# A change to a kernel

A Trainium2 kernel in Tile. Each change is traced through the code before it is run; then its result is given, and at the end why.

## The inputs

The reference program's inputs, by name, type and shape:

~~~text
x: float32 [1250, 512]
src: int32 [41250]
dst: int32 [41250]
L0_gnn_W1: float32 [512, 1024]
L0_gnn_att_src1: float32 [8, 128]
L0_gnn_att_dst1: float32 [8, 128]
L0_gnn_b1: float32 [1024]
L0_gnn_W2: float32 [1024, 512]
L0_gnn_att_src2: float32 [8, 64]
L0_gnn_att_dst2: float32 [8, 64]
L0_gnn_b2: float32 [512]
L1_gnn_Wq: float32 [2, 512, 512]
L1_gnn_bq: float32 [2, 512]
L1_gnn_Wk: float32 [2, 512, 512]
L1_gnn_Wv: float32 [2, 512, 512]
L1_gnn_Wo: float32 [2, 512, 512]
L1_gnn_bo: float32 [2, 512]
L1_gnn_W1: float32 [2, 256, 512]
L1_gnn_b1: float32 [2, 256]
L1_gnn_W2: float32 [2, 512, 256]
L1_gnn_b2: float32 [2, 512]
L1_gnn_g1: float32 [2, 512]
L1_gnn_beta1: float32 [2, 512]
L1_gnn_g2: float32 [2, 512]
L1_gnn_beta2: float32 [2, 512]
L1_gnn_ln_g: float32 [512]
L1_gnn_ln_b: float32 [512]
~~~

## The kernel

This version passes the check below. Parts that the changes do not touch are left out, as marked.

~~~python
import math
from contextlib import ExitStack
import concourse.bass as bass
import concourse.tile as tile
from concourse import mybir
from concourse._compat import with_exitstack
from concourse.masks import make_identity
F32 = mybir.dt.float32
F32R = mybir.dt.float32r
BF = mybir.dt.bfloat16
FP16 = mybir.dt.float16
I32 = mybir.dt.int32
AF = mybir.ActivationFunctionType
OP = mybir.AluOpType
AX = mybir.AxisListType
PSUM = bass.MemoryType.PSUM
DRAM = bass.MemoryType.DRAM
N = 1250
P = 125
NT = 10
D = 512
E = 41250
H = 8
NCK = 323
BIG = 1e30
PCS = ((0, 512), (512, 1024), (1024, 1250))
W = 25
NW = N // W
B = 5
SL = N // B
def band(k):
    lo, hi = [], []
    for n in (k * W, (k + 1) * W):
        p = n / N
        m, sd = 33.0 * n, math.sqrt(40000.0 * p * (1 - p))
        lo.append(m - 4.0 * sd - 4)
        hi.append(m + 4.0 * sd + 4)
    return max(0, int(lo[0] // 128)), min(NCK, int(-(-hi[1] // 128)))
def dap(t, off, ap):
    return bass.AP(tensor=t.tensor, offset=t.offset + off, ap=ap)
class Engines:
# ... lines 42 to 49 stand in the diff
        def __getattr__(self, name):
            f = getattr(self.engine, name)
            def call(*a, **k):
                i = f(*a, **k)
                if self.owner.pin:
                    self.owner.tc.keep_in_program_order(i)
                return i
            return call
@with_exitstack
def gnn(ctx: ExitStack, tc: tile.TileContext, x, xT, esrc, edst, W1, W1T, A1b, b1r, W2, W2T, A2b, b2r,
        WqT, WkT, WvT, WoT, F1T, F2T, vec, lnr, out):
    nc = tc.nc
    def sb(name, side=None):
        kw = {} if side is None else {"side": side}
        return tc.tile_pool(name=name, bufs=1, reuse_waits="tile", **kw)
    def psp(name):
        return tc.tile_pool(name=name, bufs=1, space=PSUM, reuse_waits="tile")
    eng = Engines(tc)
    const = ctx.enter_context(tc.tile_pool(name="const", bufs=1))
    dram = ctx.enter_context(tc.tile_pool(name="dram", bufs=1, space=DRAM))
    Cd = dram.tile([N * N], F32, name="Cd")
    Ld = dram.tile([N * N], F32, name="Ld")
    ad = [dram.tile([16 * N], F32, name=f"ad{i}") for i in range(2)]
    x1d = dram.tile([N, D], F32, name="x1d")
    xtd = dram.tile([4, 128, N], F32, name="xtd")
    LTd = dram.tile([5, P, NT, 2 * P], F32, name="LTd")
    Dd = dram.tile([NT * P * P], F32, name="Dd")
    qkd = [[[dram.tile([128, N], F32, name=f"{n}{i}{m}") for m in range(4)] for n in ("qh", "ql", "kh", "kl")] for i in range(2)]
    eng.scalar.preload_act_table_set("natural_log_exp_and_others")
    ident = const.tile([128, 128], F32, name="ident")
    make_identity(nc, ident)
    identr = const.tile([128, 128], F32R, name="identr")
    eng.vector.tensor_copy(identr, ident)
    ones = const.tile([128, 1], F32, name="ones")
    eng.vector.memset(ones, 1.0)
    eps18 = const.tile([128, 1], F32, name="eps18")
    eng.vector.memset(eps18, 1e-18)
    eps16 = const.tile([128, 1], F32, name="eps16")
    eng.vector.memset(eps16, 1e-16)
    ones64 = const.tile([P, 64], F32, name="ones64")
    eng.vector.memset(ones64, 1.0)
    eps5 = const.tile([128, 1], F32, name="eps5")
    eng.vector.memset(eps5, 1e-5)
    big = const.tile([128, 1], F32, name="big")
    eng.vector.memset(big, BIG)
    sel = const.tile([4, 128], F32R, name="sel")
    selr = const.tile([4, 128], F32, name="selr")
    selq = const.tile([4, 128], F32, name="selq")
    nc.gpsimd.iota(selr.rearrange("p (a b) -> p a b", a=2), pattern=[[1, 2], [0, 64]], base=0,
                   channel_multiplier=-1, allow_small_or_imprecise_dtypes=True)
    eng.vector.scalar_tensor_tensor(selq, selr, 2.0, selr, op0=OP.add, op1=OP.mult)
    eng.vector.tensor_scalar(sel, selq, 0.0, None, op0=OP.is_equal)
    vecs = const.tile([128, vec.shape[1]], F32, name="vecs")
    def vcol(name, l, m):
        o = {"bq": 0, "bo": 8, "f2": 16, "g1": 24, "e1": 32, "g2": 40, "e2": 48, "f1": 56}[name]
        w = 2 if name == "f1" else 4
        return vecs[:, o + l * w + m:o + l * w + m + 1]
    def split(hi, lo, src, scale=None, part=None):
        if part != 1:
            i = eng.scalar.activation(hi, src, AF.Copy, scale=1.0 if scale is None else scale)
        if part == 0:
            return i
        if scale is None:
            return eng.vector.tensor_tensor(lo, src, hi.bitcast(F32), op=OP.subtract)
        return eng.vector.scalar_tensor_tensor(lo, src, scale, hi.bitcast(F32), op0=OP.mult, op1=OP.subtract)
    def mm3(ps, pairs, first=True, last=True):
        n = len(pairs)
        for i, (a, b) in enumerate(pairs):
            for q, (u, v) in enumerate(((0, 0), (0, 1), (1, 0))):
                eng.tensor.matmul(ps, a[u], b[v], start=first and i == 0 and q == 0,
                                 stop=last and i == n - 1 and q == 2)
    def load_w(pool, stage, dram_ap, kc, n, name, scale=None, bufs=4, aug=None):
        na = n + (0 if aug is None else aug.shape[-1])
        hi = pool.tile([128, kc, na], F32R, name=name + "_hi")
        lo = pool.tile([128, kc, na], F32R, name=name + "_lo")
        for k in range(kc):
            raw = stage.tile([128, n], F32, name=name + "_raw", tag="stage", bufs=bufs)
            nc.sync.dma_start(raw, dram_ap[k * 128:(k + 1) * 128, :])
            split(hi[:, k, 0:n], lo[:, k, 0:n], raw, scale)
            if aug is not None:
                split(hi[:, k, n:], lo[:, k, n:], aug[:, k, :])
        return hi, lo
    def rowcopy(dst, t, n):
        eng.vector.tensor_copy(dst, t[:16, :n, :P])
# ... lines 134 to 141 left out
    def bcast_row(ab, adram, h, q=nc.sync):
        q.dma_start(ab[:, h, :], dap(adram, h * N, [[0, P], [1, N]]))
    def combine(pool, raw, acc, turn, A, WT, kc, cc, dst):
# ... lines 145 to 147 left out
        def chunk(c):
            wt = raw()[:, 0:kc * 128]
# ... lines 150 to 154 left out
        def back():
            row = raw()[:16, 0:kc * 128]
# ... lines 157 to 160 left out
            eng.scalar.activation(dst, t, AF.Copy)
# ... lines 162 to 168 left out
    def counts(j):
        cr = cp.tile([P, N], F32, name="cr", bufs=2)
        nc.sync.dma_start(cr, dap(Cd, j * P * N, [[N, P], [1, N]]))
        return cr
    def neg_log(dst, src, tmp):
        eng.scalar.activation(tmp, src, AF.Ln, bias=eps18[:P])
        eng.scalar.activation(dst, src, AF.Identity, scale=-2 * BIG, bias=big[:P])
        eng.vector.scalar_tensor_tensor(dst, tmp, -1.0, dst, op0=OP.mult, op1=OP.max)
    def prep(j, cr, ln):
# ... lines 178 to 186 left out
        if lo:
            nc.sync.dma_start(dap(Ld, o, [[N, P], [1, lo]]), cr[:, 0:lo])
        if hi < N:
            nc.sync.dma_start(dap(Ld, o + hi, [[N, P], [1, N - hi]]), cr[:, hi:])
        nc.sync.dma_start(dap(Ld, o + lo, [[N, P], [1, P]]), cb[:, 1])
        nc.sync.dma_start(dap(Dd, j * P * P, [[P, P], [1, P]]), cr[:, lo:hi])
        return cr
    with sb("px", "right") as px, sb("pa") as pa, psp("pspa") as pp:
# ... lines 195 to 235 left out
        def windows(k0, k1):
            for kk in range(k0, k1):
# ... lines 238 to 243 left out
                nc.sync.dma_start(dap(Cd, 2 * kk * P * SL, [[SL, P], [P * SL, 2], [1, SL]]), ct)
        def raw_tile():
            return pa.tile([128, N], F32, name="raw", bufs=3)
        raw = raw_tile()
# ... lines 248 to 254 left out
        for k in range(4):
            raw = raw_tile()
            nc.sync.dma_start(raw, xT[k * 128:(k + 1) * 128, :])
            split(xh[:, k], xl[:, k], raw)
        W1h = px.tile([128, 4, 1040], F32R, name="W1h")
        W1l = px.tile([128, 4, 1040], F32R, name="W1l")
        for k in range(4):
            raw = raw_tile()
            nc.sync.dma_start(raw[:, 16:1040], W1[k * 128:(k + 1) * 128, :])
            eng.scalar.activation(raw[:, 0:16], A1s[:, k, :], AF.Copy)
            split(W1h[:, k], W1l[:, k], raw[:, 0:1040])
# ... lines 266 to 288 left out
        eng.vector.tensor_reduce(csr, csum, axis=AX.X, op=OP.add)
# ... lines 290 to 292 left out
        eng.vector.tensor_scalar(bad_f, cst, float(E), None, op0=OP.not_equal)
# ... lines 294 to 296 left out
        with tc.If(rv > 0):
            kw = pa.tile([128, NCK], F32, name="kw")
            eng.vector.tensor_copy(kw, key)
            with tc.For_i(0, NW, 1) as k:
                ps = pp.tile([P, SL], F32, name="fps", tag="cps", bufs=2)
                for c in range(NCK):
                    L = pa.tile([128, SL], BF, name="L", bufs=22)
# ... lines 304 to 357 left out
    def transpose_p(pp, src, dst, engines=("a", "a")):
        transposed_out(transposed(pp, src), dst, engines)
    def transposed(pp, src):
        ts = []
        for b, (i0, i1) in enumerate(((0, 8), (8, 10))):
            t = pp.tile([128, 2, 512] if b == 0 else [P, 1, 512], F32, name="ptA" if b == 0 else "ptB",
                        bufs=transpose_p.bufs[b])[:P]
            for i in range(i0, i1):
                u = i - i0
                eng.tensor.transpose(t[:, u // 4, (u % 4) * P:(u % 4 + 1) * P], src[:, i * P:(i + 1) * P], ident[:P, :P])
            ts.append((t, i0, i1))
        return ts
    def transposed_out(ts, dst, engines=("a", "a")):
        for b, (t, i0, i1) in enumerate(ts):
            n = min(4, i1 - i0)
            sv = t[:, :, 0:n * P].rearrange("p a (b c) -> p a b c", c=P)
            dv = dst(i0, i1).rearrange("p (a b) c -> p a b c", b=n)
# ... lines 375 to 380 left out
    hext2 = h2p.tile([P, NT, D], F32, name="hext2")
    acol2 = h2p.tile([P, NT, 16], F32, name="acol2")
    with sb("g1") as gp, psp("psg1") as pp:
# ... lines 384 to 386 left out
        transpose_p.bufs = (2, 1)
        st = {}
        def weights():
            b1t = st["b1t"] = gp.tile([P, 1024], F32, name="b1t")
            b2t = st["b2t"] = gp.tile([P, D], F32, name="b2t")
            nc.sync.dma_start(b1t, dap(b1r, 0, [[0, P], [1, 1024]]))
            nc.sync.dma_start(b2t, dap(b2r, 0, [[0, P], [1, D]]))
# ... lines 394 to 400 left out
            steps.append(lambda: [tc.keep_in_program_order(split(W2h[:, :, D:], W2l[:, :, D:], A2s, None, q)) for q in range(2)])
            def load(k):
                raw = gp.tile([128, 1024], F32, name="wt", bufs=2)[:, 0:D]
                nc.sync.dma_start(raw, W2[k * 128:(k + 1) * 128, :])
                split(W2h[:, k, 0:D], W2l[:, k, 0:D], raw)
            return steps + [lambda k=k: load(k) for k in range(8)]
        def proj2(j, hh, hl, hf):
# ... lines 408 to 412 left out
            e1 = min(c1, D)
            eng.vector.tensor_tensor(hext2[:, j, c0:e1], pv[:, :e1 - c0], st["b2t"][:, c0:e1], op=OP.add)
            if c1 > D:
                eng.scalar.activation(acol2[:, j, :], pv[:, D - c0:], AF.Copy)
# ... lines 417 to 441 left out
        fill = []
        def pv(n):
# ... lines 444 to 465 left out
            if h % 4 == 3:
                fill.append(lambda: hidden(j, h // 4, y))
            if h == 7:
                fill.append(lambda: proj2(j, *st["hl", j], 0))
                fill.append(lambda: proj2(j, *st.pop(("hl", j)), 1))
# ... lines 471 to 479 left out
        for n in range(U + 3):
# ... lines 481 to 485 left out
            if n == 3:
                fill.extend(weights())
            if 2 <= n < U + 2:
                tr(n - 2)
            for _ in range(2 if len(fill) > 3 else 1):
                if fill:
                    fill.pop(0)()
            if n >= 3:
                pv(n - 3)
        while fill:
            fill.pop(0)()
# ... lines 497 to 500 left out
    def rstd(pool, dst, var, n):
# ... lines 502 to 504 left out
        eng.scalar.activation(t, var, AF.Ln, bias=eps5[:np_])
        eng.scalar.activation(y, t, AF.Exp, scale=-0.5)
        eng.vector.scalar_tensor_tensor(t, var, 1e-5, y, op0=OP.add, op1=OP.mult)
        eng.vector.scalar_tensor_tensor(t, t, -0.5, y, op0=OP.mult, op1=OP.mult)
        eng.vector.scalar_tensor_tensor(dst, t, 1.5, y, op0=OP.add, op1=OP.mult)
    def stats(pool, src, dst):
        n = src.shape[-1]
        w = {512: 512, 1250: 250}[n]
        st_ = pool.tile([128, n // w, 6], F32, name="bst", bufs=2)[:src.shape[0]]
        for i in range(n // w):
            eng.vector.bn_stats(st_[:, i, :], src[:, i * w:(i + 1) * w])
        eng.vector.bn_aggr(dst, st_.rearrange("p a b -> p (a b)"))
# ... lines 517 to 542 left out
    with sb("g2") as gp, psp("psg2") as pp:
# ... lines 544 to 546 left out
        transpose_p.bufs = (2, 1)
# ... lines 548 to 551 left out
        def load_l(j):
            Lt = gp.tile([P, N], F32, name="Lt", bufs=2)
            nc.sync.dma_start(Lt, dap(Ld, j * P * N, [[N, P], [1, N]]))
            nc.sync.dma_start(Lt[:, j * P:(j + 1) * P], dap(Dd, j * P * P, [[P, P], [1, P]]))
            return Lt
        def load_d(j):
            st["Ld"] = gp.tile([P, P], F32, name="Ldg", bufs=1)
            nc.sync.dma_start(st["Ld"], dap(Ld, j * P * (N + 1), [[N, P], [1, P]]))
        def turn_l(j, i0):
            n = min(4, NT - i0)
            t = pp.tile([P, 4, P], F32, name="pt", bufs=4)[:, 0:n]
            for i in range(n):
                src = st["L"][:, (i0 + i) * P:(i0 + i + 1) * P] if i0 + i != j else st["Ld"]
                eng.tensor.transpose(t[:, i], src, ident[:P, :P])
            later(1, "a", lambda: turned_l(j, i0, t))
        def turned_l(j, i0, t):
            n = t.shape[1]
            lt = gp.tile([128, D], F32, name="raw", bufs=2)[:P, 0:n * P].rearrange("p (a b) -> p a b", b=P)
            eng.scalar.activation(lt, t, AF.Copy)
            nc.sync.dma_start(LTd[j // 2, :, i0:i0 + n, j % 2 * P:j % 2 * P + P], lt)
# ... lines 572 to 600 left out
        def pv(b):
# ... lines 602 to 610 left out
            def turn_o():
                if m == 0:
                    st["nat", j] = pp.tile([P, D], F32, name="nat", bufs=1)
# ... lines 614 to 618 left out
        def finish(j):
            y = gp.tile([P, D], F32, name="y", bufs=2)
            sc = gp.tile([P, 8], F32, name="sc", bufs=2)
            xj = gp.tile([P, D], F32, name="xj", bufs=1)
# ... lines 623 to 634 left out
            def log_sum():
                ej = gp.tile([P, D], F32, name="ej", bufs=1)
# ... lines 637 to 683 left out
        def load_w0(nm, k):
            if nm not in W0:
                W0[nm] = [w0.tile([128, 4, D], F32R, name=f"w{nm}_{p}") for p in "hl"]
            wh, wl = W0[nm]
            sc = 0.125 if nm == "q" else 1.0
            raw = gp.tile([128, D], F32, name="raw", bufs=2)
            nc.sync.dma_start(raw, (WqT if nm == "q" else WkT)[0, k * 128:(k + 1) * 128, :])
            later(1, "a", lambda: eng.scalar.activation(wh[:, k], raw, AF.Copy, scale=sc))
            later(1, "v", lambda: eng.vector.scalar_tensor_tensor(wl[:, k], raw, sc, wh[:, k].bitcast(F32),
                                                                 op0=OP.mult, op1=OP.subtract))
        def proj(nm, m, c0):
            wh, wl = W0[nm]
            c1 = c0 + 2 * P
            drain = c1 == N
            ps = pp.tile([128, 512], F32, name="pj", tag="nat" if drain and st["d"] % 3 == 2 else "pj",
                         bufs=1 if drain and st["d"] % 3 == 2 else 2)[:, :c1 - c0]
            st["d"] += 1
            mm = slice(m * 128, (m + 1) * 128)
            mm3(ps, [((wh[:, k, mm], wl[:, k, mm]), (ah[:, k, c0:c1], al[:, k, c0:c1])) for k in range(4)])
            hi, lo = qk_evac(w0, 0, nm == "q", m, c0, c1, ps)
            later(1, "a", hi)
            later(1, "v", lo)
        U = 4 * NT
        st["d"] = 0
        for k in range(8):
            at_unit.setdefault((5 + k // 2 * 4, "p"), []).append(lambda k=k: load_w0("qk"[k // 4], k % 4))
        def run(kind):
            for f in at_unit.pop((st["n"], kind), ()):
                f()
        vq = []
        def spare(all=False):
            while vq:
                vq.pop(0)()
                if not all:
                    break
        eng.pin = True
        G.prepare()
        b = 0
        while b < U or at_unit:
            st["n"] = b
            run("p")
            run("a")
            for f in at_unit.pop((b, "v*"), ()):
                vq.extend(f())
            vq.extend(at_unit.pop((b, "v"), ()))
            if b < U:
                masked(b)
                spare()
                h = 2 * (b % 4)
                st["bs", b], (s1, s2) = G.shift(b // 4, [h, h + 1], st.pop("am"))
                s1()
                mix(b, 0)
                s2()
                spare()
                mix(b, 1)
            spare(True)
            if 1 <= b < U + 1:
                tr(b - 1)
            if 2 <= b < U + 2:
                pv(b - 2)
            run("t")
            if b < U and b % 4:
                turn_l(b // 4, b % 4 * 4 - 4)
            if b < U:
                exp(b, 0)
                exp(b, 1)
            b += 1
        eng.pin = False
    h2_pool.__exit__(None, None, None)
    w0_pool.__exit__(None, None, None)
    vp = ctx.enter_context(sb("vp"))
    vt = vp.tile([P, NT, D], F32, name="vt")
    vp.tile([128, 192], F32, name="gap")
    sp = ctx.enter_context(sb("slots"))
    def slot(name):
        return sp.tile([128, 2 * N], F32R, name=name, tag="slot", bufs=4)
    K2s = []
    for i in range(2):
        t = sp.tile([128, 2, N], F32R, name=f"K2{i}")
        for hh in range(2):
            eng.vector.tensor_copy(t[0:4, hh], sel[:, 64 * hh:64 * hh + 1].to_broadcast([4, N]))
        K2s.append(t)
    def weight(dram_ap, kc, n, name, scale=None, pin=False):
        h_ = slot(name + "h")
        if kc * n > N:
            l_ = slot(name + "l")[:, 0:kc * n].rearrange("p (k n) -> p k n", k=kc)
        else:
            l_ = h_[:, N:N + kc * n].rearrange("p (k n) -> p k n", k=kc)
        h_ = h_[:, 0:kc * n].rearrange("p (k n) -> p k n", k=kc)
        w = 1024 // n
# ... lines 774 to 780 stand in the diff
                tc.keep_in_program_order(i)
        return (h_, l_), [(lambda k=k: load(k), lambda k=k: part(k, 0), lambda k=k: part(k, 1)) for k in range(0, kc, w)]
    def nothing():
        pass
    def at_once(steps):
        for step in steps:
            for f in step:
                f()
    def dense(pp, w_, xs, groups, done, after=(), add=None):
        after = list(after)
        for grp in groups:
            pss = [pp.tile([128, 512], F32, name="pf", bufs=dense.bufs) for _ in grp]
            if add is not None:
                for r in range(2):
                    for (m, c), ps in zip(grp, pss):
                        c0, c1 = PCS[c]
                        eng.tensor.matmul(ps[:, :c1 - c0], identr, add[r][:, m, c0:c1], start=(r == 0), stop=False)
            for i, (k, xh, xl) in enumerate(xs):
                for (m, c), ps in zip(grp, pss):
                    c0, c1 = PCS[c]
                    mm = slice(m * 128, (m + 1) * 128)
                    mm3(ps[:, :c1 - c0], [((w_[0][:, k, mm], w_[1][:, k, mm]), (xh[:, c0:c1], xl[:, c0:c1]))],
                        first=(i == 0 and add is None), last=(i == len(xs) - 1))
            for (m, c), ps in zip(grp, pss):
                c0, c1 = PCS[c]
                done(m, c0, c1, ps[:, :c1 - c0])
            at_once(after[:1])
            after = after[1:]
        at_once(after)
    dense.bufs = 8
    def rows(*ms):
        return [(m, c) for m in ms for c in range(3)]
    def blocks(h_, l_, pos=lambda k: k, n=4):
        return [(k, h_[:, pos(k)], l_[:, pos(k)]) for k in range(n)]
    def bnorm(pool, y, l, gn, en, m):
        mv = pool.tile([128, 2], F32, name="bmv", bufs=2)
        stats(pool, y, mv)
        rs = pool.tile([128, 2], F32, name="brs", bufs=3)
        rstd(pool, rs[:, 0:1], mv[:, 1:2], 1)
        eng.vector.tensor_tensor(rs[:, 0:1], rs[:, 0:1], vcol(gn, l, m), op=OP.mult)
        eng.vector.scalar_tensor_tensor(rs[:, 1:2], mv[:, 0:1], -1.0, rs[:, 0:1], op0=OP.mult, op1=OP.mult)
        eng.vector.tensor_tensor(rs[:, 1:2], vcol(en, l, m), rs[:, 1:2], op=OP.add)
        return rs
    def k_load(l, m):
# ... lines 825 to 831 stand in the diff
    def final_norms(fp, st1, x1s, lg):
        mv = fp.tile([P, NT, 2], F32, name="mv")
        rs = fp.tile([P, 2, NT], F32, name="rs")
        s2 = fp.tile([P, 3, NT], F32, name="s2")
        rs2 = fp.tile([P, 2, NT], F32, name="rs2")
        for j in range(NT):
            eng.vector.bn_aggr(mv[:, j], st1[:, j].rearrange("p a b -> p (a b)"))
        rstd(fp, rs[:, 0], mv[:, :, 1], NT)
        eng.vector.scalar_tensor_tensor(rs[:, 1], mv[:, :, 0], -1.0, rs[:, 0], op0=OP.mult, op1=OP.mult)
        G_ = 2
        for g in range(0, NT, G_):
            js = slice(g, g + G_)
            for j in range(g, g + G_):
                xj = x1s[j // 4][:, j % 4]
                y = vt[:, j]
                eng.scalar.activation(y, y, AF.Identity, scale=rs[:, 0, j:j + 1], bias=rs[:, 1, j:j + 1])
                eng.vector.tensor_tensor(y, y, lg, op=OP.mult)
                eng.vector.tensor_tensor_reduce(out=y, in0=y, in1=xj, scale=1.0, scalar=0.0, op0=OP.add, op1=OP.add,
                                                accum_out=s2[:, 0, j:j + 1])
            eng.vector.tensor_scalar(s2[:, 0, js], s2[:, 0, js], -1.0 / D, None, op0=OP.mult)
            for j in range(g, g + G_):
                sq = fp.tile([128, 512], F32, name="f", bufs=3)[:P]
                eng.scalar.activation(sq, vt[:, j], AF.Square, bias=s2[:, 0, j:j + 1], accum_out=s2[:, 1, j:j + 1])
            eng.vector.tensor_scalar(s2[:, 2, js], s2[:, 1, js], 1.0 / D, None, op0=OP.mult)
            rstd(fp, rs2[:, 0, js], s2[:, 2, js], G_)
            for j in range(g, g + G_):
                eng.vector.tensor_scalar(vt[:, j], vt[:, j], s2[:, 0, j:j + 1], rs2[:, 0, j:j + 1], op0=OP.add, op1=OP.mult)
                nc.sync.dma_start(out[j * P:(j + 1) * P, :], vt[:, j])
    W = {}
    W["v"], steps = weight(WvT[0], 4, 512, "wv")
    at_once(steps)
    pos = lambda k: k
    es = ExitStack()
    for l in range(2):
        with sb(f"pj{l}") as pj, psp(f"pspj{l}") as pp:
            for w_, isq in ((lambda: W["q"], True), (lambda: W["k"], False)) if l else ():
                def done(m, c0, c1, ps):
                    for f in qk_evac(pj, l, isq, m, c0, c1, ps):
                        f()
                grps = [rows(0, 1), rows(2), rows(3)] if isq else [rows(m) for m in range(4)]
                W["k" if isq else "v"], after = weight((WkT if isq else WvT)[l], 4, 512, "w", pin=True)
                dense(pp, w_(), blocks(ah, al, pos), grps, done, after)
        with sb(f"at{l}") as at, psp(f"psat{l}") as pp:
            st = {}
            fill = []
            FF = {}
            qh, ql = qkd[l][:2]
            G = 20
            def add_lb(g):
                xg = x1d[g * P:(g + 1) * P, :]
# ... lines 882 to 894 stand in the diff
                s = slice(i * P, (i + 1) * P)
                mm3(ps, [((xh[:, s], xl[:, s]), (W["v"][0][:, k, :], W["v"][1][:, k, :])) for k, xh, xl in blocks(ah, al, pos)])
                eng.scalar.activation(vt[:, i, :], ps, AF.Copy)
            def fills(n):
                m = n // 5
                if n % 5 == 1 and m < 3:
                    KS[m + 1], s1 = k_load(l, m + 1)
                    for f in s1:
                        f()
                elif n == 15:
                    FF["wo"], s1 = weight(WoT[l], 4, 512, "wo")
                    FF["w1"], s2 = weight(F1T[l], 4, 256, "w1")
                    fill.extend(s1 + s2)
            def load_q(n, two):
# ... lines 909 to 921 stand in the diff
                    st["m", n] = at.tile([P, 2, 2], F32, name="mx", bufs=2)
                q1, K1 = st["q1", n], KS[n // 5][0]
                S = pp.tile([128, N], F32, name="S", bufs=1)[:P]
                for c0, c1 in PCS:
                    eng.tensor.matmul(S[:, c0:c1], q1[:, hh, jj * P:(jj + 1) * P], K1[:, hh, c0:c1], start=True, stop=True)
                eng.vector.tensor_tensor_reduce(out=S, in0=S, in1=st["L", n, jj], scale=1.0, scalar=-1e28, op0=OP.subtract,
                                               op1=OP.max, accum_out=st["m", n][:, jj, hh:hh + 1])
            def shift(n):
                q2, mm = st["q2", n], st.pop(("mm", n))
                x = pp.tile([128, N], F32, name="S", bufs=1)[:4, 0:252]
                for jj in range(2):
                    eng.tensor.matmul(x[:, jj * 126:(jj + 1) * 126], mm[:, jj, :], identr[:P, 0:126], start=True, stop=True)
                x = x.rearrange("p (a b) -> p a b", a=2)[:, :, 0:P]
                eng.scalar.activation(q2[0:4].rearrange("p h (a b) -> p h a b", a=2), x[:, None].to_broadcast([4, 2, 2, P]),
                                      AF.Copy)
            def scores(n, k):
                q1, q2, (K1, K2) = st["q1", n], st["q2", n], KS[n // 5]
                t = pp.tile([128, 2, 512], F32, name="ST", bufs=2)[:P]
                for hh in range(2):
                    for u in range(2):
                        i = slice((2 * k + u) * P, (2 * k + u + 1) * P)
                        ps = t[:, hh, 250 * u:250 * u + 250]
                        eng.tensor.matmul(ps, K1[:, hh, i], q1[:, hh], start=True, stop=False)
                        eng.tensor.matmul(ps, K2[0:68, hh, i], q2[0:68, hh], start=False, stop=True)
                w = st["w", n, k] = at.tile([P, 2, 2, 250], F32, name="w", bufs=WB)
                wf = w.rearrange("p a b c -> p a (b c)")
                lt = st.pop(("LT", n, k)).rearrange("p a b -> p (a b)")
                eng.vector.tensor_tensor(wf, t[:, :, 0:500], lt[:, None].to_broadcast([P, 2, 500]), op=OP.subtract)
            def exps(n, k):
                w = st["w", n, k]
                eng.scalar.activation(w, w, AF.Exp)
                if k == 1:
                    st["acc"] = at.tile([P, 2, 2, 250], F32, name="acc", bufs=1)
                if k:
                    eng.gpsimd.tensor_tensor(st["acc"], st["w", n, 0] if k == 1 else st["acc"], w, op=OP.add)
                if k == 4:
                    a2 = st["a2", n] = at.tile([P, 2, 250], F32, name="a2", bufs=2)
                    eng.gpsimd.tensor_tensor(a2, st["acc"][:, :, 0], st["acc"][:, :, 1], op=OP.add)
            def pv(n, k, between):
                w = st["w", n, k]
                m = n // 5
                if k == 0:
                    st["o", n] = pp.tile([128, 2, 250], F32, name="o", bufs=1)
                for u in range(2):
                    i = 2 * k + u
                    for hh in range(2):
                        c = (2 * m + hh) * 64
                        eng.tensor.matmul(st["o", n][64 * hh:64 * hh + 64, 0], vt[:, i, c:c + 64], w[:, hh, u],
                                         start=(i == 0), stop=(i == NT - 1))
                    if u == 0 and between:
                        between()
                if k < 4:
                    return
                o, a2 = st.pop(("o", n)), st.pop(("a2", n))
                for hh in range(2):
                    eng.tensor.matmul(o[64 * hh:64 * hh + 64, 1], ones64, a2[:, hh], start=True, stop=True)
                oe = st["oe", n] = at.tile([128, 2, 250], F32, name="oe", bufs=2)
                eng.scalar.activation(oe, o, AF.Copy)
            def inverse(n):
                oe = st["oe", n]
                r = st["r", n] = at.tile([128, 250], F32, name="r", bufs=2)
                eng.scalar.activation(r, oe[:, 1], AF.Ln, bias=eps16)
                eng.scalar.activation(r, r, AF.Exp, scale=-1.0)
                eng.gpsimd.tensor_tensor(oe[:, 1], oe[:, 1], r, op=OP.mult)
            def scaled(n):
                m, g = divmod(n, 5)
                r, oe = st.pop(("r", n)), st.pop(("oe", n))
                gs = slice(250 * g, 250 * g + 250)
                def hi():
                    eng.vector.scalar_tensor_tensor(r, oe[:, 1], 2.0, r, op0=OP.subtract, op1=OP.mult)
                    eng.scalar.activation(ah[:, m, gs], r, AF.Copy, scale=-1.0)
                return [lambda: eng.vector.tensor_tensor(r, oe[:, 0], r, op=OP.mult), hi,
                        lambda: eng.vector.scalar_tensor_tensor(al[:, m, gs], r, -1.0, ah[:, m, gs].bitcast(F32),
                                                                op0=OP.mult, op1=OP.subtract)]
            def negated(n):
                if ("mm", n) not in st:
                    st["mm", n] = at.tile([P, 2, 4], F32R, name="mm", bufs=2)
                mm, mx = st["mm", n], st["m", n]
                return [lambda: eng.vector.tensor_scalar(mm[:, :, 0:2], mx, -1.0, None, op0=OP.mult),
                        lambda: eng.vector.scalar_tensor_tensor(mm[:, :, 2:4], mx, -1.0, mm[:, :, 0:2].bitcast(F32),
                                                                op0=OP.mult, op1=OP.subtract)]
            eng.pin = True
            KS = {}
            KS[0], steps = k_load(l, 0)
            for f in steps:
                f()
            if l:
                fill.extend(add_lb(g) for g in range(NT))
            due = {}
            LTB, WB, LAG = 5, 5, 3
            load_q(0, False)
            load_q(0, True)
            load_q(1, False)
            load_row(0, 0)
            load_row(0, 1)
            for k in range(LTB - 1):
                load_col(0, k)
            T = 5 * G
            for t in range(-8, T + 5):
                n, k = divmod(t, 5)
                if k == 0 and 0 <= n < G - 2:
                    load_q(n + 2, False)
                if k == 0 and 0 <= n < G - 1:
                    load_q(n + 1, True)
                if k in (1, 3) and -1 <= n < G - 2:
                    load_row(n + 2, k // 2)
                if 0 <= t < T - LTB + 1:
# ... lines 1029 to 1035 stand in the diff
                if k == 3 and 2 <= n <= G:
                    small = scaled(n - 2)
                if k == 3 and -1 <= n < G - 1:
                    small[0:0] = negated(n + 1)[:1]
                    small[2:2] = negated(n + 1)[1:]
                for f in small[:4]:
                    f()
                if k != 3 and 0 <= n + 1 + (k == 4) < G and t > -7:
                    largest(n + 1 + (k == 4), (k + 1) % 5)
                if 0 <= t < T:
                    scores(n, k)
                due.pop((t, "v"), nothing)()
                for f in small[4:]:
                    f()
                if t < 2:
                    values(t + 8)
                if LAG <= t < T + LAG:
                    pv(*divmod(t - LAG, 5), (lambda: shift(n + 1)) if k == 3 and n < G - 1 else None)
                elif k == 3 and -1 <= n < G - 1:
                    shift(n + 1)
                if 0 <= t < T:
                    exps(n, k)
                due.pop((t, "a"), nothing)()
                if k == 3 and 1 <= n <= G:
                    inverse(n - 1)
            for f in scaled(G - 1):
                f()
            eng.pin = False
        xtp = (es if l == 0 else ctx).enter_context(sb(f"xt{l}"))
        with sb(f"ff{l}") as fp, psp(f"psff{l}") as pp:
            dense.bufs = 6 if l else 8
            xt = xtp.tile([128, 4, N], F32, name="xt")
            for m in range(4):
                nc.sync.dma_start(xt[:, m], xtd[m])
            bh = fp.tile([128, 4, N], F32R, name="bh")
            bl = fp.tile([128, 4, N], F32R, name="bl")
            w2, steps = weight(F2T[l], 2, 512, "w2")
            at_once(steps)
            if l == 0:
                W["q"], steps = weight(WqT[1], 4, 512, "wq", 0.125)
                at_once(steps)
            pend, late = [], []
            pin = tc.keep_in_program_order
            def stage1(bn, gn, en, norm):
                def done(m, c0, c1, ps):
                    while late and c0 == 0:
                        late.pop(0)()
                    if norm is norm2:
                        eng.scalar.activation(xt[:, m, c0:c1], ps, AF.Identity, bias=vcol(bn, l, m))
                    else:
                        eng.vector.scalar_tensor_tensor(xt[:, m, c0:c1], ps, vcol(bn, l, m), xt[:, m, c0:c1], op0=OP.add, op1=OP.add)
                    if c1 == N:
                        fin = norm(*pend.pop(0)) if pend else None
                        pend.append((m, bnorm(fp, xt[:, m], l, gn, en, m)))
                        if fin:
                            fin()
                return done
            def flush(norm):
                while pend:
                    norm(*pend.pop(0))()
                while late:
                    late.pop(0)()
            def norm1(m, rs):
                pin(eng.scalar.activation(bh[:, m], xt[:, m], AF.Identity, scale=rs[:, 0:1], bias=rs[:, 1:2]))
                pin(eng.scalar.activation(xt[:, m], xt[:, m], AF.Identity, scale=rs[:, 0:1], bias=rs[:, 1:2]))
                return lambda: pin(eng.vector.tensor_tensor(bl[:, m], xt[:, m], bh[:, m].bitcast(F32), op=OP.subtract))
            def norm2(m, rs):
                q = second(m)
                if l == 0:
                    pin(eng.scalar.activation(ah[:, q], xt[:, m], AF.Identity, scale=rs[:, 0:1], bias=rs[:, 1:2]))
                pin(eng.scalar.activation(xt[:, m], xt[:, m], AF.Identity, scale=rs[:, 0:1], bias=rs[:, 1:2]))
                def fin():
                    if l == 0:
                        pin(eng.vector.tensor_tensor(al[:, q], xt[:, m], ah[:, q].bitcast(F32), op=OP.subtract))
                        nc.sync.dma_start(xtd[m], xt[:, m])
                    else:
                        late.append(lambda: turn_back(m))
                return fin
            st1 = fp.tile([P, NT, 4, 6], F32, name="st1") if l else None
            def turn_back(m):
# ... lines 1116 to 1130 left out
            if l:
                lg = fp.tile([P, D], F32, name="lg")
                nc.sync.dma_start(lg, dap(lnr, 0, [[0, P], [1, D]]))
                x1s = [t[:P, 2:4].rearrange("p a b -> p (a b)")[:, 0:4 * D].bitcast(F32) for t in (ah, al)]
                x1s = [t.rearrange("p (a b) -> p a b", a=4) for t in x1s]
                x1s.append(sp.tile([128, 1024], F32, name="raw", bufs=3)[:P].rearrange("p (a b) -> p a b", a=2))
# ... lines 1137 to 1146 left out
def _layout(i):
# ... lines 1148 to 1152 left out
    for n in ("src", "dst"):
# ... lines 1154 to 1167 left out
    r["lnr"] = c(np.stack([i["L1_gnn_ln_g"], i["L1_gnn_ln_b"]]))
    return r
_ORDER = ["x", "xT", "esrc", "edst", "W1", "W1T", "A1b", "b1r", "W2", "W2T", "A2b", "b2r",
          "WqT", "WkT", "WvT", "WoT", "F1T", "F2T", "vec", "lnr"]
def _build(arrays):
# ... lines 1173 to 1177 left out
    args.append(nc.dram_tensor("out_0_dram", (N, D), mybir.dt.from_np(np.dtype("float32")),
# ... lines 1179 to 1188 left out
~~~

## The check

Each version is built for the chip and then run in the instruction-level simulator with its race detector on. The run must end, and the outputs must be finite and agree with the reference within bounds. A version can fail by a data race, a semaphore race, a deadlock, NaN or inf, wrong values, a read of memory that it has not written, or a refusal by the build. The simulator fills memory that was never written with NaN and refuses most reads of bytes that still belong to an earlier tile. Tile gives a tile its slot at its first write; tiles of one tag take their slots in the order in which the code first writes them, while other ready work may be reordered; a deadlock over slots is found when the kernel is built.

## Change 1, to the kernel above

~~~diff
--- before.py
+++ after.py
@@ -42,8 +42,8 @@
     def __init__(self, tc):
         self.tc = tc
         self.pin = False
-        self.vector, self.scalar, self.tensor, self.gpsimd = (
-            self.Queue(self, e) for e in (tc.nc.vector, tc.nc.scalar, tc.nc.tensor, tc.nc.gpsimd))
+        self.vector, self.scalar, self.tensor, self.gpsimd, self.sync = (
+            self.Queue(self, e) for e in (tc.nc.vector, tc.nc.scalar, tc.nc.tensor, tc.nc.gpsimd, tc.nc.sync))
     class Queue:
         def __init__(self, owner, engine):
             self.owner, self.engine = owner, engine
@@ -774,7 +774,7 @@
         raws = {}
         def load(k):
             raw = raws[k] = sp.tile([128, 1024], F32, name="raw", bufs=3).rearrange("p (k n) -> p k n", k=w)
-            nc.sync.dma_start(raw, dram_ap[k * 128:(k + w) * 128, :].rearrange("(k p) n -> p k n", p=128))
+            eng.sync.dma_start(raw, dram_ap[k * 128:(k + w) * 128, :].rearrange("(k p) n -> p k n", p=128))
         def part(k, q):
             i = split(h_[:, k:k + w], l_[:, k:k + w], raws[k], scale, q)
             if pin:
@@ -825,7 +825,7 @@
         _, _, kh, kl = qkd[l]
         K1, K2 = slot("K1").rearrange("p (a b) -> p a b", a=2), K2s[m % 2]
         def put(dst, src):
-            return lambda: nc.sync.dma_start(dst.bitcast(F32), src[m].rearrange("(h p) s -> p h s", h=2))
+            return lambda: eng.sync.dma_start(dst.bitcast(F32), src[m].rearrange("(h p) s -> p h s", h=2))
         return (K1, K2), [put(K1[0:64], kh), put(K1[64:128], kh), put(K2[4:68], kl)]
     def second(m):
         return (m + 2) % 4
@@ -882,13 +882,13 @@
                 ts = []
                 def load():
                     t = sp.tile([128, 1024], F32, name="raw", bufs=3)[:P].rearrange("p (a b) -> p a b", a=2)
-                    nc.sync.dma_start(t[:, 0], xg)
-                    nc.sync.dma_start(t[:, 1], dap(lnr, D, [[0, P], [1, D]]))
+                    eng.sync.dma_start(t[:, 0], xg)
+                    eng.sync.dma_start(t[:, 1], dap(lnr, D, [[0, P], [1, D]]))
                     ts.append(t)
                 def work():
                     t = ts.pop()
                     eng.vector.tensor_tensor(t[:, 0], t[:, 0], t[:, 1], op=OP.add)
-                    nc.sync.dma_start(xg, t[:, 0])
+                    eng.sync.dma_start(xg, t[:, 0])
                 return load, nothing, work
             def values(i):
                 ps = pp.tile([128, 2, 512], F32, name="ST", bufs=2)[:P, 0]
@@ -909,13 +909,13 @@
                 m, g = divmod(n, 5)
                 q = st["q2" if two else "q1", n] = at.tile([128, 2, 250], F32R, name="q2" if two else "q1", bufs=2 if two else 3)
                 for dst, src in ((q[4:68], qh),) if two else ((q[0:64], qh), (q[64:128], ql)):
-                    nc.sync.dma_start(dst.bitcast(F32), src[m][:, 250 * g:250 * g + 250].rearrange("(h p) t -> p h t", h=2))
+                    eng.sync.dma_start(dst.bitcast(F32), src[m][:, 250 * g:250 * g + 250].rearrange("(h p) t -> p h t", h=2))
             def load_row(n, jj):
                 t = st["L", n, jj] = at.tile([P, N], F32, name="lr", bufs=2)
-                nc.sync.dma_start(t, dap(Ld, (2 * (n % 5) + jj) * P * N, [[N, P], [1, N]]))
+                eng.sync.dma_start(t, dap(Ld, (2 * (n % 5) + jj) * P * N, [[N, P], [1, N]]))
             def load_col(n, k):
                 t = st["LT", n, k] = at.tile([P, 2, 250], F32, name="lt", bufs=LTB)
-                nc.sync.dma_start(t, LTd[n % 5, :, 2 * k:2 * k + 2])
+                eng.sync.dma_start(t, LTd[n % 5, :, 2 * k:2 * k + 2])
             def largest(n, k):
                 jj, hh = divmod(k, 2)
                 if k == 0:
@@ -1029,7 +1029,7 @@
                     load_col(*divmod(t + LTB - 1, 5))
                 if k == 0 and 0 <= n < G:
                     fills(n)
-                if fill:
+                if fill and t % 2:
                     load, due[t + 2, "a"], due[t + 3, "v"] = fill.pop(0)
                     load()
                 small = []
~~~

### Trace

1. The hunks, in order.
 - `Engines.__init__`: adds `self.sync`, a `Queue` around `tc.nc.sync`. Five targets, five engines.
 - `weight.load`: the DMA into tag "raw" (pool `sp`, 3 slots) goes through `eng.sync`.
 - `k_load.put`: the three DMAs into K1 (tag "slot", 4 slots) and `K2s[m % 2]`.
 - `add_lb`: two loads into a "raw" tile and the store to `xg` in `x1d`.
 - `load_q` (q1 with 3 slots, q2 with 2), `load_row` ("lr", 2), `load_col` ("lt", 5).
 - Loop: `if fill and t % 2` pops a fill item only on odd t.
 No matmul, PSUM tile, shape or access pattern changes.

2. What does the wrapper alter? `call` runs `f(*a, **k)` on the same arguments and, when `self.owner.pin` is true, calls `self.owner.tc.keep_in_program_order(i)`. The DMAs thus keep their engine, SP, and their operands; Tile still derives the waits from accesses. The new effect is that SP can no longer let a ready DMA overtake one that is still waiting for its slot. The body of that builder call is not printed; the name says program order, and the argument is an instruction just as for ScalarE.

3. Does any wait get dropped? The Trainium skill states that DMAs on one queue do not complete in order, so a DMA reading what another wrote needs the first one's completion semaphore. The pin adds issue order only, and Tile still sees each tile access. The load of `xg`, the add and the store to `xg` form a tracked chain, and each g has its own P rows. No unordered access arises from this.

4. The real suspicion: a pinned load that claims a slot whose old tile is read or stored later in program order. If that later user is itself a pinned SP DMA, the load waits for the store, and the store sits behind the load. Each tag has to be run by hand.

5. "raw" in `add_lb`, layer 1. Ten items stand in `fill` before the loop, which starts at t = -8. Python's `-7 % 2` is 1, so pops occur at t = -7, -5, -3, ..., 11, item g at t = 2g - 7. `work` is stored at `due[t + 3, "v"]`, so it runs at 2g - 4.
 - g=0 loads at -7, adds and stores at -4.
 - g=1 loads at -5, works at -2; g=2 loads at -3, works at 0.
 - g=3 loads at -1 into the slot of g=0, whose store was emitted at -4. That precedes it.
 - g=9 loads at 11 into the slot of g=6, which worked at 8.
 Had every t popped an item, g=3 would load at -5, and g=0 would store in the same trip at -5 but after the load: exactly the cycle of step 4. The parity condition removes it.

6. Does `due` still get served when t is even? `due.pop((t, "v"), nothing)()` stands outside the changed condition, so -4, -2, ..., 14 are all reached. Keys of different items are distinct, since pop times differ.

7. Weight fills at n == 15. At t = 75, k == 0, `fills(15)` appends wo's two steps (`w = 1024 // 512 = 2`, k = 0 and 2) and w1's single one (`w = 4`). 75 is odd, so pops are at 75, 77, 79, with ScalarE parts at 77, 79, 81 and VectorE parts at 78, 80, 82. The range ends at T + 4 = 104, so everything runs before the block closes. Three raw tiles in three slots, and the last layer-1 `add_lb` store went out at t = 14. `FF["wo"]` and `FF["w1"]` are complete here.

8. Tag "slot" for those weights. From layer 0's `wvh`, `wvl`, the sequence is K1_0, K1_1, then K1_2 and K1_3 over the slots of wvh and wvl, woh over K1_0, wol over K1_1, w1h over K1_2. `values(t + 8)` last reads Wv at t = 1, and K1_2 is loaded at t = 30 (n = 6). K1_2's last reader is `scores(14, 4)` at t = 74, and w1h is first written at 81. In layer 1 K1_0 and K1_1 take the slots of Wk, whose readers are in the earlier `dense`. `K2s[0]` is reloaded at t = 30, after `scores(4, 4)` at t = 24; `K2s[1]` at t = 55, after `scores(9, 4)` at 49.

9. q1 and q2. At t = 5n, `load_q(n + 2, False)` reuses q1 of n - 1, whose last reader `scores(n - 1, 4)` ran at 5n - 1; `largest` used it earlier. `load_q(n + 1, True)` reuses q2 of n - 1, with the same last reader. For n = 1: q1[3] over q1[0] and q2[2] over q2[0], read last at t = 4. For n = 18 only q2[19] is loaded, over q2[17], read last at 89. The load of q2[4:68] and `shift` writing q2[0:4] keep their order, as `shift(n + 1)` comes at k == 3.

10. "lr". `largest(0, 0)` runs at t = -6, `(0, 1)` at -5; `load_row(1, 0)` at -4 takes L(0, 0), already read. `(0, 2)` runs at -4 and `(0, 3)` at -3; `load_row(1, 1)` at -2 takes L(0, 1). Middle trips repeat this at k = 1 and 3. The last, n = 17, loads row 19, whose predecessor's users were again one trip earlier at latest. `largest` is skipped at k == 3, so no later reader hides there.

11. "lt". Four columns are loaded before the loop, the fifth at t = 0 by `load_col(0, 4)`. At trip t, column t + 4 takes the slot of column t - 1, popped and read by `scores` at trip t - 1. The margin is one trip, yet the reader is earlier in the code. The last load is t = 95, column 99.

12. SP blocking elsewhere: the store of item g waits for VectorE's add, which VectorE reaches after its earlier pinned work. That work needs row and column loads emitted earlier on SP. Every dependency points backward in program order, so running the code in order is a valid schedule and no cycle forms. Outside `eng.pin = True` (the `dense` weights, w2, wq) the wrapper leaves DMAs unpinned.

13. Weighing. Operands and values are unchanged; the later fill pace still finishes. The riskiest place is the pinned `add_lb` load of g = 3 against g = 0's store over three raw slots, closed by `if fill and t % 2`. The remaining risk is the unseen handling of a DMA by `keep_in_program_order`. The forecast is that the version passes; were it to fail, a slot deadlock would be the likeliest form.

Verdict before the run: it passes the check (chance of passing: 88 in 100).

### Result

The version passed the check.

## Why change 1 passed

A near version deadlocked:

~~~text
DeadlockException: Deadlock detected!
Tile raw_16443 (needed by I-16444, InstDMACopy from kernel.py::53) is waiting for a slot of tag 'raw' (without tag= or offset=, a tile's tag is its name) of pool 'slots' (bufs=3); all of that tag's slots are held by raw_16386, raw_16403, raw_16420.
Tile S_16580 (needed by I-16581, InstMatmult from kernel.py::53) is waiting for a slot of tag 'S' (without tag= or offset=, a tile's tag is its name) of pool 'psat1' (bufs=1); all of that tag's slots are held by S_16549.
If the tiles on a line above must be live at the same time, raise bufs= for their tag or give some of them another tag.
  line 1186, in kernel: nc = _build(arrays)
[cut]
~~~

From that version to this one:

~~~diff
--- before.py
+++ after.py
@@ -1030,5 +1030,5 @@
                 if k == 0 and 0 <= n < G:
                     fills(n)
-                if fill:
+                if fill and t % 2:
                     load, due[t + 2, "a"], due[t + 3, "v"] = fill.pop(0)
                     load()
~~~

The place where this could most easily break is layer 1's `add_lb`. Its loads and its `xg` store now go through `eng.sync`, and with `eng.pin = True` they are kept in program order. A "raw" slot (`bufs=3`) is freed only once the item's store has gone, so item g+3's load must stand after item g's store in the code.

With `if fill and t % 2`, item g loads at t = 2g - 7 and its `work` runs at 2g - 4. Item 3 loads at -1, after item 0's store at -4.

With plain `if fill:` item g loads at g - 8 and works at g - 5. Item 3 then calls `load()` at t = -5, earlier in that trip than `due.pop((t, "v"), nothing)()`, which issues item 0's store. The load needs the slot, and the store that frees it is pinned behind the load.

The message fits: `raw_16443` waits while `raw_16386`, `raw_16403` and `raw_16420` hold all three slots. It does not name the store. The line about `S_16580` is likely a consequence: `largest` needs row loads that queue on SP behind the stuck one.

The deciding rule, program order against slot release, comes from the code and the message.

On a chip. No chip run of this version is shown, and a pass in the simulator leaves that open.

The trace in hindsight. Step 5 decided the case: it recounted the pops (-7 to 11), the works at 2g - 4 and the three slots, and it named the exact cycle of the near version, "g=3 would load at -5". Steps 7 to 11 recount correctly, among them pops at 75, 77 and 79, `w1h` first written at 81, and column 99 loaded at t = 95. Step 2 rested on a guess from the name `keep_in_program_order`, whose body is not printed. The pass shows that the builder accepts pinned DMAs, and the near version's deadlock likely shows that the order binds them.

To carry over. When DMAs on a queue become pinned to program order, check for each tag that the store or last read freeing a slot stands in the code before the pinned load that reuses it, counting the trips between load and store against `bufs`.
